# A change to a kernel

A Trainium2 kernel in raw Bass. Each change is traced through the code before it is run; then its result is given, and at the end why.

## The inputs

From the reference program:

~~~python
kernel_name = 'mk_seq_preln_d2_jaxref_r8_0d22b3'
~~~

The reference program's inputs, by name, type and shape:

~~~text
L0_attn_x: float32 [8, 512, 128]
L0_attn_Wq: float32 [128, 128]
L0_attn_Wk: float32 [128, 128]
L0_attn_Wv: float32 [128, 128]
L0_attn_Wbeta: float32 [128, 16]
L0_attn_Wg: float32 [128, 128]
L0_attn_Wout: float32 [128, 128]
L0_attn_ln_g: float32 [128]
L0_attn_ln_b: float32 [128]
L0_ffn_rw1: float32 [128, 512]
L0_ffn_rb1: float32 [512]
L0_ffn_rw2: float32 [512, 8]
L0_ffn_rb2: float32 [8]
L0_ffn_ew1: float32 [8, 128, 512]
L0_ffn_eb1: float32 [8, 512]
L0_ffn_ew2: float32 [8, 512, 128]
L0_ffn_eb2: float32 [8, 128]
L1_attn_ln_w: float32 [128]
L1_attn_ln_b: float32 [128]
L1_attn_Wq: float32 [128, 64]
L1_attn_Wk: float32 [128, 64]
L1_attn_Wv: float32 [128, 128]
L1_attn_gk_w1: float32 [128, 16]
L1_attn_gk_w2: float32 [16, 64]
L1_attn_gk_b2: float32 [64]
L1_attn_Wg: float32 [128, 128]
L1_attn_rms_w: float32 [8]
L1_attn_Wo: float32 [128, 128]
L1_attn_W1: float32 [128, 256]
L1_attn_b1: float32 [256]
L1_attn_W2: float32 [256, 128]
L1_attn_b2: float32 [128]
L1_ffn_router_w: float32 [128, 16]
L1_ffn_router_b: float32 [16]
L1_ffn_w1: float32 [16, 128, 256]
L1_ffn_b1: float32 [16, 256]
L1_ffn_w2: float32 [16, 256, 128]
L1_ffn_b2: float32 [16, 128]
~~~

## The kernel

This version passes the check below. Parts that the changes do not touch are left out, as marked.

~~~python
import concourse.bass as bass
from concourse import mybir
from contextlib import ExitStack
class Steps:
    def __init__(self, eng, sem):
        self.eng, self.sem, self.count = eng, sem, 0
    def done(self, ins):
        ins.then_inc(self.sem, 1)
        self.count += 1
        self.eng.wait_ge(self.sem, self.count)
def build(nc, I, out):
    f32, f16, i32, u32 = mybir.dt.float32, mybir.dt.float16, mybir.dt.int32, mybir.dt.uint32
# ... lines 13 to 15 left out
    MUL, ADD, SUB, MAX = ALU.mult, ALU.add, ALU.subtract, ALU.max
    B, T, C = I["L0_attn_x"].shape
    NT = T // 128
    TILES = B * NT
# ... lines 20 to 22 left out
    E0, TOP0, CAP, HC0 = 8, 2, 512, 4
    ROWS = E0 * CAP
# ... lines 25 to 27 left out
    SCALE = 1024.0
    bts = bass.ts
    ctx = ExitStack()
    with ctx:
        def sb(name, shape, dt=f32):
            return ctx.enter_context(nc.sbuf_tensor(name, shape, dt))
        def sem(name):
            return ctx.enter_context(nc.semaphore(name))
        resid = sb("resid", [128, TILES, C])
        A1 = sb("A1", [128, B * T])
        A23 = sb("A23", [128, 2 * B * T])
        A2, A3 = A23[:, 0:B * T], A23[:, B * T:2 * B * T]
# ... lines 40 to 43 left out
        def carve(k, n=1):
            return scratch[:, k * 1024:(k + n) * 1024]
# ... lines 46 to 54 left out
        spread = sb("spread", [8, B, 128])
# ... lines 56 to 58 left out
        epsc = sb("epsc", [128, 1])
# ... lines 60 to 69 left out
        eb2 = sb("eb2", [E0, C])
# ... lines 71 to 85 left out
        def bank(n, k=1):
            return PS[:, n, :] if k == 1 else PS[:, n:n + k, :]
        RW, ID, NOWHERE = C + 4, C, 16384
        YROWS = TOP0 * TILES * 128
        disp = nc.dram_tensor("disp", (ROWS, RW), f32).ap()
        y_rows = nc.dram_tensor("y_rows", (YROWS, C), f32).ap()
        HEAD = 4
        HID5 = (2, 3)
        def at(n, k=0):
            return n + (HEAD + 1 - k)
        SIGNALS = {
# ... lines 97 to 110 stand in the diff
        }
        signals = {n: sem(n) for v in SIGNALS.values() for n in v}
        def S(name):
            return signals[name]
        def start_signals(eng, who):
            for n in SIGNALS[who]:
                eng.sem_inc(S(n), HEAD)
        s_x = s_fetched = [sem(f"x_then_outputs_loaded{k}") for k in range(2)]
        X_LOADS = 16 * B // 2
        stage_done, s_w0, s_w, s_wm, s_out = (
            sem(n) for n in ("stage_done", "w0_loaded", "w_loaded", "experts_loaded", "out_written"))
        s_const, s_colsT, s_cols = sem("consts_ready"), sem("cols_transposed"), sem("cols_copied")
# ... lines 123 to 131 stand in the diff
        s_act = sem("act_steps8")
        s_pool = sem("pool_steps0")
        s_var, s_std = sem("token_variances"), sem("token_deviations")
        PAIRS = DK // 2
# ... lines 136 to 138 left out
        def stage_end(eng, k):
            eng.drain().then_inc(stage_done, 1)
            eng.wait_ge(stage_done, ended(k))
# ... lines 142 to 152 left out
            return v[:, :].rearrange("p (d t) -> p d t", t=T)
        sg0 = A4
        kR, qR, vR, bkR = by_row(A1), by_row(A2), by_row(A3), by_row(A5)
        kS, qS = by_row(A6), by_row(A7)
# ... lines 157 to 165 stand in the diff
        eo = A1[:, :].rearrange("p (n c) -> p n c", c=C)
        e0w1 = A6[:, :].rearrange("p (e h) -> p e h", e=E0)
        e0w2 = A7[:, :].rearrange("p (e i c) -> p e i c", e=E0, c=C)
        z = A1[:, :].rearrange("p (n c) -> p n c", c=C)
        v1, sg1 = A3, A4
        kq_hl = A2[:, :].bitcast(f16).rearrange("p (s n) -> p s n", s=2)
        gate = A5[:, 0:2048]
        gate_hl = A5[:, 2048:4096].bitcast(f16).rearrange("p (s n) -> p s n", s=2)
# ... lines 174 to 182 left out
        def halves(k):
            return [carve(k)[:, u * 512:(u + 1) * 512] for u in range(2)]
# ... lines 185 to 216 left out
        o_std = [carve(7)[:, 512 + NT * u:512 + NT * u + NT] for u in range(2)]
        x_mv = carve(7)[:, 520:520 + 2 * TILES].rearrange("p (n s) -> p n s", s=2)
        x_rstd = carve(7)[:, 584:584 + TILES]
        out_ids = carve(7)[:, 616:616 + TOP0 * TILES].bitcast(i32).rearrange("p (k n) -> p k n", k=TOP0)
# ... lines 221 to 231 left out
        hid11 = carve(10).rearrange("p (i t) -> p i t", i=2)
        xn12 = carve(9)[:, 0:512].rearrange("p (n c) -> p n c", c=C)
# ... lines 234 to 253 left out
        hid = [carve(2 * u + 2, 2).rearrange("p (i t) -> p i t", i=4) for u in range(2)]
# ... lines 255 to 272 left out
        picked = routing(96, 32, f16)
        oh5 = [v.rearrange("p (k n e) -> p k n e", k=TOP0, e=E0) for v in routing(128, 64)]
        id5 = [v.rearrange("p (k n) -> p k n", k=TOP0) for v in routing(192, 8)]
        lg5_T = carve(8)[0:E0, 512:1024]
        place = by_expert(carve(8)[:, 0:32])
        placed = carve(8)[:, 32:96].rearrange("p (k n e) -> p k n e", k=TOP0, e=E0)
# ... lines 279 to 285 stand in the diff
        block = ctx.enter_context(nc.Block())
        @block.sync
        def _(sp):
            xv = I["L0_attn_x"].rearrange("b (n p) c -> b p n c", p=128)
            for b in range(B):
                sp.dma_start(resid[:, b * NT:(b + 1) * NT, :], xv[b]).then_inc(s_x[b // (B // 2)], 16)
            for dst, name in ((w_b, "Wbeta"), (w_q, "Wq"), (w_k, "Wk"), (w_g, "Wg"), (w_v, "Wv")):
                sp.dma_start(dst[:, :], I["L0_attn_" + name]).then_inc(s_w0, 16)
            count = 0
            def load(dst, src):
                nonlocal count
                sp.dma_start(dst, src).then_inc(s_w, 16)
# ... lines 298 to 331 left out
            for b in range(B):
                rows_b = slice(H * b, H * b + H)
                sp.wait_ge(S("k_copied"), at(b))
                sp.dma_start(kR[rows_b], kS[:, b, :]).then_inc(s_kin, 16)
                sp.wait_ge(S("beta"), at(b))
                sp.dma_start(beta[rows_b, :], bS[0:H, b, :]).then_inc(s_bin, 16)
                sp.wait_ge(S("v_copied"), at(b))
                sp.dma_start(vR[rows_b], vS[:, b, :]).then_inc(s_vin, 16)
            sp.wait_ge(S("q_copied"), at(B - 1))
            for b in range(B):
                sp.dma_start(qR[H * b:H * b + H], qS[:, b, :]).then_inc(s_qin, 16)
            sp.wait_ge(stage_done, ended(1))
            for k in range(ROWS // 1024):
                sp.dma_start(disp[bts(k, 1024), :].rearrange("(p r) c -> p r c", p=128),
                             zeros[:, :].unsqueeze(1).to_broadcast([128, 8, RW])).then_inc(s_zeroed, 16)
            for k in range(YROWS // 1024):
                sp.dma_start(y_rows[bts(k, 1024), :].rearrange("(p r) c -> p r c", p=128),
                             zeros[:, 0:C].unsqueeze(1).to_broadcast([128, 8, C])).then_inc(s_zeroed, 16)
            sp.wait_ge(S("kk_pool"), at(KK_POOL - 1))
            for d in range(D):
                sp.wait_ge(S("o_row"), at(d))
                for b in range(2):
                    sp.dma_start(o0[d:128:D, bts(b, T)], vR[H * b:H * b + H, d, :]).then_inc(s_back[0], 16)
            for b in range(2, B):
                sp.dma_start(o0[:, bts(b, T)], vR[H * b:H * b + H]).then_inc(s_back[b // 2], 16)
            sp.wait_ge(stage_done, ended(3))
# ... lines 358 to 364 stand in the diff
            sp.wait_ge(s_eo, 16 * E0 * NT)
            sp.wait_ge(stage_done, ended(6))
            yv = y_rows.rearrange("(k n p) c -> k p n c", k=TOP0, p=128)
            for b in range(B):
                if b >= 2:
                    sp.wait_ge(s_fetched[b % 2], X_LOADS + 16 * TOP0 * (b // 2))
                for k in range(TOP0):
                    sp.dma_start(fetched[k][:, bts(b, NT), :], yv[k][:, bts(b, NT), :]).then_inc(s_fetched[b % 2], 16)
            sp.wait_ge(S("moe_added"), at(B - 1))
            sp.dma_start(e1w1[:, :].rearrange("p (e h) -> p e h", e=E1), I["L1_ffn_w1"].rearrange("e c h -> c e h")).then_inc(s_wm, 16)
            sp.dma_start(e1w2[:, :].rearrange("p (e i c) -> p e i c", e=E1, c=C),
                         I["L1_ffn_w2"].rearrange("e (i p) c -> p e i c", p=128)).then_inc(s_wm, 16)
            ov = out.rearrange("b (n p) c -> b p n c", p=128)
            for b in range(B):
                sp.wait_ge(S("m1_bias"), at(b))
                sp.wait_ge(S("m1_acc"), at(b * E1 + E1 - 1))
                sp.dma_start(ov[b], resid[:, b * NT:(b + 1) * NT, :]).then_inc(s_out, 16)
            sp.wait_ge(s_out, 16 * B)
        @block.gpsimd
        def _(pool):
# ... lines 385 to 449 left out
                        cut = (len(ahead) + 1) // 2
                        for m in (ahead[:cut] if p == 1 else ahead[cut:]):
                            decay_products(i + 1, m)
            stage_end(pool, 3)
            st.done(pool.iota(out_ids, pattern=[[TILES * 128, TOP0], [128, TILES]], base=0, channel_multiplier=1))
            def write_ids(b):
                if b >= RING5:
                    pool.wait_ge(s_scattered[b % RING5], 16 * TOP0 * NT)
# ... lines 458 to 464 stand in the diff
                pool.wait_ge(S("rows5"), at(b))
                pool.wait_ge(S("ids5"), at(b))
# ... lines 467 to 475 stand in the diff
            for b in range(B):
# ... lines 477 to 483 stand in the diff
                    pool.indirect_dma_start(out=y_rows[:, :], in_=eo[:, ex * NT + t, :], in_offset=None,
                                            out_offset=bass.IndirectOffsetOnAxis(
                                                ap=xd[:, ex * NT + t, ID:ID + 1].bitcast(i32), axis=0),
                                            bounds_check=YROWS - 1, oob_is_err=False).then_inc(s_eo, 16)
            stage_end(pool, 6)
# ... lines 489 to 494 left out
            def pair_sum(n):
                pool.wait_ge(S("r_prod"), at(n))
                pool.tensor_tensor(prod[n % 2][:, 0, :], prod[n % 2][:, 0, :], prod[n % 2][:, 1, :],
                                   ADD).then_inc(S("r_pair"), 1)
# ... lines 499 to 505 left out
            for b in range(B):
                pool.wait_ge(S("o1_sq"), at(b))
                pool.wait_ge(S("sg_silu"), at(b))
                pool.tensor_tensor(o1[:, bts(b, T)], o1[:, bts(b, T)], sg1[:, bts(b, T)], MUL).then_inc(S("og1"), 1)
            stage_end(pool, 9)
            def low_weights(k):
                pool.wait_ge(S("w_high"), at(k))
# ... lines 513 to 515 left out
            def add_up(c):
                xs = resid[:, bts(c, NT), :]
                pool.wait_ge(S("z_added"), at(c))
                st.done(pool.tensor_tensor(xs, xs, z[:, bts(c, NT), :], ADD))
                pool.tensor_tensor(xs, xs, bcast[:, 24:152].unsqueeze(1).to_broadcast([128, NT, C]),
                                   ADD).then_inc(S("x_b2"), 1)
# ... lines 522 to 526 left out
            for b in range(B):
                for e in range(E1):
                    n = b * E1 + e
                    pool.wait_ge(S("m1_high"), at(n))
# ... lines 531 to 536 left out
        def _(act):
# ... lines 538 to 567 left out
            A_(bcast[:, :], bank(7)[:, 0:152], ACT.Copy).then_inc(s_cols, 1)
            act.wait_ge(s_colsT, 2)
            A_(gk1T, bank(3)[0:16, 0:128], ACT.Copy).then_inc(s_cols, 1)
# ... lines 571 to 579 left out
            A_(nr[:, 0, :], bank(4), ACT.Sqrt).then_inc(s_nrm, 1)
            for b in range(B):
                act.wait_ge(S("p2_mm"), at(b))
                A_(resid[:, bts(b, NT), :].rearrange("p n c -> p (n c)"), bank(b % 2), ACT.Copy).then_inc(S("p2_copied"), 1)
# ... lines 584 to 587 left out
            A_(nr[:, 1, :], bank(5), ACT.Sqrt).then_inc(s_nrm, 1)
            for i in range(D):
                for j in range(D):
# ... lines 591 to 595 left out
                    A_(bank(n % 2), kk_pair(a, m)[:, max(i, j) % 2, :], ACT.Identity, scale=-1.0, bias=1.0).then_inc(S("r0_decay"), 1)
# ... lines 597 to 601 left out
            def deviation_o(b):
                act.wait_ge(S("o_var"), at(b))
                act.wait_ge(S("x_added"), at(b, 2))
                A_(o_std[b % 2], bank(7)[:, 0:NT], ACT.Sqrt, bias=epsc[:, 0:1]).then_inc(S("o_std"), 1)
            def deviation_x5(b):
                act.wait_ge(S("x_var"), at(b))
                A_(x_rstd[:, bts(b, NT)], x_mv[:, bts(b, NT), 1], ACT.Sqrt, bias=epsc[:, 0:1]).then_inc(S("x_std"), 1)
            def xT5_copy(b):
                u = b % 2
# ... lines 611 to 617 stand in the diff
                n = b * HC0 + h
                act.wait_ge(S("lgT5_mm"), at(b, 2))
                act.wait_ge(S("hid5_mm"), at(n))
                A_(hid[b % 2][:, h, :], bank(HID5[n % 2]), ACT.Relu,
                   bias=cols[:, RB1 + h:RB1 + h + 1]).then_inc(S("hid5"), 1)
            def lgT5_copy(b):
                act.wait_ge(S("lgT5_mm"), at(b))
                act.wait_ge(S("lg5_mm"), at(b, 1))
                A_(lg5_T, bank(5)[0:E0, :], ACT.Copy).then_inc(S("lg5_T"), 1)
# ... lines 627 to 632 left out
            for b in range(B):
                for h in range(HC0):
# ... lines 635 to 637 left out
                if b + 2 < B:
                    square_o(b + 2)
                lgT5_copy(b)
                if b + 1 < B:
# ... lines 642 to 667 stand in the diff
                A_(r7[:, 0, bts(b, NT)], v, ACT.Sqrt, bias=epsc[:, 0:1])
                A_(r7[:, 1, bts(b, NT)], v, ACT.Sqrt, scale=1.0 + EPS, bias=eps2[:, 0:1]).then_inc(S("x_std"), 1)
            def make_h(b):
                act.wait_ge(S("transposed"), 2 * B + at(b, 2))
                act.wait_ge(S("h_scalars"), at(b))
                for t in range(NT):
                    g = b * NT + t
                    last = A_(xn[b % 2][:, t, :], resid[:, g, :], ACT.Identity, scale=r7[:, 1, g:g + 1],
# ... lines 676 to 683 left out
            def stage7(b):
                half = slice(64 * (b % 2), 64 * (b % 2) + 64)
                act.wait_ge(S("kq_mm"), at(b))
                A_(kq_hl[:, 0, bts(b, T)], bank(6 + b % 2), ACT.Copy).then_inc(S("kq_high"), 1)
                act.wait_ge(S("v_mm7"), at(b))
                A_(v1[:, bts(b, T)], bank(2), ACT.Copy).then_inc(S("v_copied7"), 1)
# ... lines 690 to 692 left out
                A_(sg1[:, bts(b, T)], bank(3), ACT.Copy).then_inc(S("sg_7"), 1)
# ... lines 694 to 773 left out
            def gelu11(c, h):
                act.wait_ge(S("mlp_mm"), at(c, 1))
                act.wait_ge(S("hid11_mm"), at(2 * c + h))
                A_(hid11[:, h, :], bank(6), ACT.Gelu,
                   bias=cols[:, AB1 + h:AB1 + h + 1]).then_inc(S("hid11"), 1)
            def x_copies(c):
                act.wait_ge(S("tr12"), at(c))
                act.wait_ge(S("lg12_mm"), at(c, 1))
                A_(x_hl[:, bass.ds(c * (2 * T), T)], bank(6), ACT.Copy).then_inc(S("x_high"), 1)
                A_(xT12, bank(6), ACT.Copy).then_inc(S("xs12"), 1)
            def exponentials(c):
                act.wait_ge(S("lg_less"), at(c))
                A_(exp_P, lg_P, ACT.Exp).then_inc(S("lg_exp"), 1)
            def coefficients_transposed(b):
                act.wait_ge(S("m1_cT_mm"), at(b))
                act.wait_ge(S("m1_bias_mm"), at(b, 1))
                A_(cT, bank(6)[0:E1, :], ACT.Copy).then_inc(S("m1_cT"), 1)
            def deviation_z(c):
                act.wait_ge(S("z_stats"), at(c))
                A_(std_z[:, bts(c, NT)], mv_z[:, bts(c, NT), 1], ACT.Sqrt, bias=epsc[:, 0:1]).then_inc(S("z_std"), 1)
# ... lines 794 to 807 left out
            def all_experts(b, last_batch):
                for e in range(E1):
                    n = b * E1 + e
                    act.wait_ge(S("m1_low"), at(n, 2))
                    for h in range(HC1):
                        act.wait_ge(S("m1_hid_mm"), at(n * HC1 + h))
                        A_(h_full[e % 2][:, h * T:(h + 1) * T], bank((e * HC1 + h) % 4), ACT.Gelu, scale=1.0 / SCALE,
                           bias=cols[:, MB1 + e * HC1 + h:MB1 + e * HC1 + h + 1]).then_inc(S("m1_hid"), 1)
                    act.wait_ge(S("m1_hid"), at(n * HC1 + HC1 - 1))
                    act.wait_ge(S("m1_out_mm"), at(n, 4))
                    A_(h_high[e % 4], h_full[e % 2], ACT.Copy).then_inc(S("m1_high"), 1)
# ... lines 819 to 831 stand in the diff
                all_experts(b, False)
            all_experts(B - 1, True)
            act.drain().then_inc(stage_done, 1)
        @block.vector
        def _(dve):
            V = nc.vector
            TT, TS, STT = V.tensor_tensor, V.tensor_scalar, V.scalar_tensor_tensor
# ... lines 839 to 842 left out
            def norm_scalars(st, n):
# ... lines 844 to 849 left out
                STT(out=var[:, :], in0=var[:, :], scalar=1.0 / C, in1=tmpb[:, :], op0=MUL, op1=ADD).then_inc(s_var, 1)
# ... lines 851 to 859 left out
            for half in range(2):
                dve.wait_ge(s_x[half], 16 * (B // 2))
                with dve.Fori(half * (B // 4), (half + 1) * (B // 4)) as i:
                    for u in range(2):
                        tile_stats(resid, 2 * i + u).then_inc(S("stats"), 1)
# ... lines 865 to 916 left out
            def read(n):
# ... lines 918 to 921 left out
                TT(p_ring[n % 2], bank(2 + 2 * (n % 2), 2), qR[:, 2 * p:2 * p + 2, :], MUL).then_inc(S("r0_prod"), 1)
            def row_out(i):
                dve.wait_ge(S("r0_acc"), at(i * HALF + HALF - 1))
                TT(vR[:, i, :], bank(6 + i % 2), nr[:, 1, :], MUL).then_inc(S("o_row"), 1)
# ... lines 926 to 938 left out
            def gate_o(b):
                dve.wait_ge(S("o_sq"), at(b))
                dve.wait_ge(S("proj_o"), at(b, 2))
                TT(yg5[b % 2], bank(0), sg0[:, bts(b, T)], MUL).then_inc(S("yg5"), 1)
# ... lines 943 to 949 left out
            def add_o(b):
                u = b % 2
                dve.wait_ge(S("o_std"), at(b))
                links.done(V.reciprocal(o_std[u], o_std[u]))
                dve.wait_ge(S("proj_o"), at(b))
                for t in range(NT):
                    g = b * NT + t
                    last = STT(out=resid[:, g, :], in0=bank(4)[:, t * C:(t + 1) * C], scalar=o_std[u][:, t:t + 1],
                               in1=resid[:, g, :], op0=MUL, op1=ADD)
# ... lines 959 to 961 left out
            def normalise5(b):
                dve.wait_ge(S("ids5"), at(b))
                dve.wait_ge(S("x_std"), at(b))
# ... lines 965 to 971 stand in the diff
                TT(lg5[u], bank(6)[:, 0:NT * E0].rearrange("p (n e) -> p n e", e=E0),
                   bcast[:, 0:E0].unsqueeze(1).to_broadcast([128, NT, E0]), ADD).then_inc(S("lg5_added"), 1)
                dve.wait_ge(S("lg5_added"), at(b))
                for t in range(NT):
                    last = V.max(top5[u][:, t, :], lg5[u][:, t, :])
                links.done(last)
                V.tensor_copy(top0[:, :, bts(b, NT)], top5[u][:, :, 0:TOP0].rearrange("p n k -> p k n"))
# ... lines 979 to 984 left out
                TT(by_expert(picked[u][:, 0:NT * E0]), oh5[u][:, 0], oh5[u][:, 1], ADD).then_inc(S("picked"), 1)
            def place_picks(b, u):
# ... lines 987 to 989 left out
                TT(carry, carry, bank(6)[:, 64:64 + E0], ADD).then_inc(S("placed"), 1)
# ... lines 991 to 997 left out
                TT(slot_to[:, :, bts(b, NT)], row, over_cap, ADD).then_inc(S("slots"), 1)
# ... lines 999 to 1004 left out
            for b in range(B):
# ... lines 1006 to 1009 left out
                if b + 2 < B:
                    gate_o(b + 2)
                route(b, b % 2)
# ... lines 1013 to 1032 stand in the diff
                for k in range(TOP0):
                    for t in range(NT):
                        g = b * NT + t
                        last = STT(out=resid[:, g, :], in0=fetched[k][:, g, :], scalar=coef0[:, k, g:g + 1],
                                   in1=resid[:, g, :], op0=MUL, op1=ADD)
                    if k < TOP0 - 1:
                        links.done(last)
# ... lines 1040 to 1051 stand in the diff
            def kq_low(b, u):
                dve.wait_ge(S("kq_high"), at(b))
                c = bts(b, T)
                TT(kq_hl[:, 1, c], bank(6 + u), kq_hl[:, 0, c], SUB).then_inc(S("kq_low"), 1)
            def gates(m):
                dve.wait_ge(S("gate_ln"), at(m))
                STT(out=gb[m % GA], in0=gate[:, bts(m, T)], scalar=0.0, in1=ga[m % GA], op0=ALU.min,
                    op1=SUB).then_inc(S("gate_log"), 1)
            def gates_low(m):
                c = bts(m, T)
# ... lines 1062 to 1069 stand in the diff
                if b + 3 < B:
# ... lines 1071 to 1076 stand in the diff
            def scan(n):
                dve.wait_ge(S("r_c"), at(n))
                dve.wait_ge(S("r1_e"), at(n))
                dve.wait_ge(S("r_prod"), at(n, 1))
                for j in range(2):
                    last = V.tensor_tensor_scan(out=state[:, j, :], data0=bank(2 + j), data1=cbuf[n % 2][:, j, :],
                                                initial=0.0, op0=MUL, op1=ADD)
                last.then_inc(S("r_scanned"), 1)
            def read_out(n):
# ... lines 1086 to 1088 left out
                TT(prod[n % 2], bank(4, 2), state, MUL).then_inc(S("r_prod"), 1)
# ... lines 1090 to 1102 left out
            def gate_y(b):
# ... lines 1104 to 1106 left out
                STT(out=yg[:, bts(b, T)], in0=o1[:, bts(b, T)], scalar=cols[:, RMSW:RMSW + 1], in1=bank(u),
                    op0=MUL, op1=MUL).then_inc(S("yg1_ready"), 1)
            def add_z(b):
                dve.wait_ge(S("proj_o1"), at(b))
                zs = z[:, bts(b, NT), :]
                TT(zs, zs, bank(4 + b % 2).rearrange("p (n c) -> p n c", c=C), ADD).then_inc(S("z_added"), 1)
# ... lines 1113 to 1119 left out
            def stats_z(c):
                stats_of(z, c, c, mv_z[:, bts(c, NT), :]).then_inc(S("z_stats"), 1)
# ... lines 1122 to 1185 left out
            dve.wait_ge(S("sg_silu"), at(B - 1))
# ... lines 1187 to 1189 left out
            dve.wait_ge(S("z_added"), at(0))
# ... lines 1191 to 1194 left out
            dve.wait_ge(S("z_added"), at(1))
# ... lines 1196 to 1217 left out
            def accumulate(b, e):
# ... lines 1219 to 1221 left out
                for t in range(NT):
                    g = b * NT + t
                    last = STT(out=resid[:, g, :], in0=bank(4 + e % 2)[:, t * C:(t + 1) * C],
                               scalar=coef[:, t, e:e + 1], in1=resid[:, g, :], op0=MUL, op1=ADD)
                last.then_inc(S("m1_acc"), 1)
            def all_experts(b, next_batch, batch_beyond):
                for e in range(E1):
# ... lines 1229 to 1253 stand in the diff
                        xs = resid[:, bts(b, NT), :]
                        dve.wait_ge(S("m1_acc"), at(b * E1 + e))
                        TT(xs, xs, bank(6).rearrange("p (n c) -> p n c", c=C), ADD).then_inc(S("m1_bias"), 1)
                        dve.wait_ge(S("m1_bias"), at(b))
                dve.wait_ge(S("m1_acc"), at(b * E1 + E1 - 1))
                if next_batch:
                    st.done(V.tensor_copy(coef, coef_next))
            for b in range(B):
                all_experts(b, b + 1 < B, b + 2 < B)
            dve.drain().then_inc(stage_done, 1)
        @block.tensor
        def _(pe):
            def mm(o, l, r, start=True, stop=True):
                return nc.tensor.matmul(o, l, r, start=start, stop=stop)
            def tile(v, t):
                return v[:, t * 128:(t + 1) * 128]
            def transposes(dst, src):
                for t in range(NT):
                    last = nc.tensor.transpose(tile(dst, t), src[:, t, :], ident[:, :])
                return last
# ... lines 1274 to 1285 left out
            def stage1(b, u, first, last, i):
# ... lines 1287 to 1289 left out
                for n, w, free, done in ((2, w_q, "q_copied", "proj_q"), (3, w_k, "k_copied", "proj_k"),
# ... lines 1291 to 1293 left out
                    mm(bank(n)[0:H, :] if w is w_b else bank(n), w[:, :], xT[u]).then_inc(S(done), 1)
# ... lines 1295 to 1299 left out
            mm(bank(7)[:, 0:152], ones[0:1, :], brow[:, :]).then_inc(s_colsT, 1)
            nc.tensor.transpose(bank(3)[0:16, 0:128], u_gk1[:, :], ident[:, :]).then_inc(s_colsT, 1)
            pe.wait_ge(s_cols, 2)
            mm(bank(2)[:, 0:64], gk1T, u_gk2[:, :]).then_inc(s_colsT, 1)
# ... lines 1304 to 1329 left out
            def centre(b):
# ... lines 1331 to 1334 left out
                mm(bank(0), center[:, :], o0[:, bts(b, T)]).then_inc(S("centred"), 1)
            def variance_o(b):
                pe.wait_ge(S("o_sq"), at(b))
                pe.wait_ge(S("o_std"), at(b, 1))
                for t in range(NT):
                    last = mm(bank(7)[:, t:t + 1], tile(sq5[b % 2], t), meancol[:, :])
                last.then_inc(S("o_var"), 1)
            def project0(b):
                pe.wait_ge(S("yg5"), at(b))
                pe.wait_ge(S("x_added"), at(b, 1))
                tokens_out(bank(4), yg5[b % 2], w_og[:, :]).then_inc(S("proj_o"), 1)
# ... lines 1346 to 1352 stand in the diff
                N = NT * E0
                mm(bank(6)[:, 32:32 + N], tri[:, :], picked[u][:, 0:N], stop=False)
                for t in range(1, NT):
                    mm(bank(6)[:, 32 + t * E0:32 + N], ones16[:, :], picked[u][:, 0:N - t * E0], start=False, stop=t == NT - 1)
                for t in range(NT):
                    last = mm(bank(6)[:, 64:64 + E0], ones16[:, :], picked[u][:, t * E0:(t + 1) * E0],
                              start=t == 0, stop=t == NT - 1)
                last.then_inc(S("counts"), 1)
            def router_hidden(b, heads):
                pe.wait_ge(S("xT_copied"), B + at(b))
                for h in heads:
                    n = b * HC0 + h
                    pe.wait_ge(S("hid5"), at(n, 2))
                    mm(bank(HID5[n % 2]), tile(w_r1, h), xT[b % 2]).then_inc(S("hid5_mm"), 1)
            def router_logits_T(b):
                pe.wait_ge(S("hid5"), at(b * HC0 + HC0 - 1))
                pe.wait_ge(S("lg5_T"), at(b, 1))
# ... lines 1370 to 1372 left out
            def router_logits(b):
                pe.wait_ge(S("lg5_T"), at(b))
# ... lines 1375 to 1385 left out
            for b in range(B):
# ... lines 1387 to 1395 left out
                if b + 2 < B:
                    variance_o(b + 2)
                router_logits(b)
# ... lines 1399 to 1404 stand in the diff
                pe.wait_ge(S("xdT"), at(e, 2))
# ... lines 1406 to 1430 stand in the diff
                if e < E0 - 2:
                    transpose_rows(e + 2)
                outputs0(e)
            stage_end(pe, 6)
# ... lines 1435 to 1439 left out
            def stage7(b):
# ... lines 1441 to 1443 left out
                mm(bank(6 + u), u_kq[:, :, :].rearrange("p s n -> p (s n)"), xT[u]).then_inc(S("kq_mm"), 1)
                pe.wait_ge(S("v_copied7"), at(b, 1))
                mm(bank(2), u_v[:, :], xT[u]).then_inc(S("v_mm7"), 1)
# ... lines 1447 to 1449 left out
                mm(bank(3), u_g[:, :], xT[u]).then_inc(S("g_mm7"), 1)
                pe.wait_ge(S("gk_copied"), at(b, 1))
                mm(bank(5)[64 * u:64 * u + 64, :], u_gk, xT[u]).then_inc(S("gk_mm"), 1)
# ... lines 1453 to 1463 left out
            def decays(n):
                b = n // PAIRS
                pe.wait_ge(S("gate_low"), at(b // 2))
# ... lines 1467 to 1471 left out
            def sum_up(n):
                b, p = n // PAIRS, n % PAIRS
                pe.wait_ge(S("r_pair"), at(n))
                if p == 0:
                    pe.wait_ge(S("o1_sq"), at(b, 1))
# ... lines 1477 to 1509 left out
            def hidden11(c, h):
                if h == 0:
                    pe.wait_ge(S("xT_copied"), 3 * B + at(c))
                pe.wait_ge(S("hid11"), at(2 * c + h, 1))
                mm(bank(6), tile(u_1, h), hT11).then_inc(S("hid11_mm"), 1)
            def outputs11(c):
                pe.wait_ge(S("hid11"), at(2 * c + 1))
# ... lines 1517 to 1521 left out
            def transpose12(c):
                pe.wait_ge(S("mlp_added"), at(c))
                pe.wait_ge(S("xn12"), at(c))
                transposes(bank(6), xn12).then_inc(S("tr12"), 1)
            def logits12(c):
                pe.wait_ge(S("xs12"), at(c))
                pe.wait_ge(S("x_low"), at(c))
# ... lines 1529 to 1548 left out
            spread_norm(7)
            project1(6)
            project1(7)
            transpose12(0)
# ... lines 1553 to 1559 stand in the diff
                    n = (b * E1 + e) * HC1 + h
                    pe.wait_ge(S("m1_hid"), at(n, 4))
                    w = slice((e * HC1 + h) * 128, (e * HC1 + h) * 128 + 128)
                    for k, (sw, sx) in enumerate(PARTS):
                        last = mm(bank((e * HC1 + h) % 4), w1_hl[:, sw, w], x_hl[:, bass.ds(b * (2 * T) + sx * T, T)],
                                  start=k == 0, stop=k == len(PARTS) - 1)
# ... lines 1566 to 1582 left out
            def all_experts(b, last_batch):
                for e in range(E1):
# ... lines 1585 to 1587 left out
                        hidden1(b + 1, e + AHEAD - E1)
                    outputs1(b, e)
                    if not last_batch:
                        if e == 0:
# ... lines 1592 to 1604 stand in the diff
                            pe.wait_ge(S("m1_bias"), at(b, 1))
                        else:
                            pe.wait_ge(S("lg12_added"), at(b + 1))
                        coefficients_transposed(b)
                    if e == 14:
                        pe.wait_ge(S("m1_cT"), at(b))
# ... lines 1611 to 1616 left out
            pe.drain().then_inc(stage_done, 1)
# ... lines 1618 to 1641 left out
~~~

## The check

Each version is built for the chip and then run in the instruction-level simulator with its race detector on. The run must end, and the outputs must be finite and agree with the reference within bounds. A version can fail by a data race, a semaphore race, a deadlock, NaN or inf, wrong values, a read of memory that it has not written, or a refusal by the build. The simulator fills memory that was never written with NaN and refuses most reads of bytes that still belong to an earlier tile.

## Change 1, to the kernel above

~~~diff
--- before.py
+++ after.py
@@ -97,14 +97,14 @@
             "pool": ["kk_pool", "r0_c", "m1_low", "r_c", "r_pair", "ids5", "x_b2", "w_low", "og1"],
             "act": ["xT_copied", "q_copied", "k_copied", "beta", "sgm1", "sq_head",
                     "r0_decay", "r_coef", "p2_copied", "o_sq", "o_std", "x_std",  "hid5",
-                    "rows5", "lg5_T", "xdT", "m0_hid",  "m1_cT", "m1_hid", "m1_high",
+                    "rows5", "lg5_T", "m0_hid",  "m1_cT", "m1_hid", "m1_high",
                     "xn7",  "kq_high", "v_copied7", "gk_copied", "sg_7", "gate_ln", "gate_high",
-                    "o1_sq", "sg_silu",   "hid11", "w_high", "lg_exp", "z_std",
+                    "o1_sq", "sg_silu",   "hid11", "w_high", "lg_exp", "z_std", "e0_high", "xd_high", "m0_high",
                     "xs12", "x_high"],
             "dve": ["stats", "xn", "v_copied", "sg_1", "bk_ready", "kk_dve", "r0_scanned", "r0_prod", "o_row", "r_scanned", "r_prod",
                     "yg5", "x_added", "x_var",  "lg5_added", "picked", "placed", "slots", "eo", "moe_added",
                     "m1_bias", "m1_acc", "h_scalars", "kq_low", "gate_log",
-                    "gate_low", "yg1_ready", "z_added",   "mlp_added", "xn12", "x_low", "lg12_added", "lg_less", "z_stats"],
+                    "gate_low", "yg1_ready", "z_added",   "mlp_added", "xn12", "e0_low", "m0_low", "xdT", "x_low", "lg12_added", "lg_less", "z_stats"],
             "pe": ["transposed", "proj_q", "proj_k", "proj_b", "proj_g", "proj_v", "ss_head", "r0_acc", "r_q", "r_acc", "p2_mm", "centred", "o_var", "proj_o",  "hid5_mm", "lgT5_mm", "lg5_mm", "counts", "trd",
                    "m0_hid_mm", "m0_out_mm", "m1_cT_mm", "m1_hid_mm", "m1_out_mm", "m1_bias_mm",  "kq_mm", "v_mm7", "g_mm7", "gk_mm", "r1_k", "r1_e",
                    "rms_mm", "rms_spread", "proj_o1",  "hid11_mm", "mlp_mm", "tr12", "lg12_mm"],
@@ -123,9 +123,9 @@
         s_nrm = sem("norms")
         s_kin, s_bin, s_vin, s_qin = (sem(f"{n}_by_head") for n in ("k", "beta", "v", "q"))
         s_diff, s_exp = sem("logits_less_largest"), sem("their_exp")
-        s_eb2_mm, s_eb2 = sem("eb2_spread"), sem("eb2_copied")
+        s_eb2_mm = sem("eb2_spread")
         s_zeroed, s_eo = sem("rows_cleared"), sem("outputs_scattered")
-        s_scattered = [sem(n) for n in ("first_tokens_scattered", "tokens_scattered")]
+        s_scattered = [sem(n) for n in ("first_tokens_scattered", "tokens_scattered", "last_tokens_scattered")]
         s_back = s_disp = [sem(f"o_by_token_then_disp{k}") for k in range(E0 // 2)]
         s_wo = sem("w_o_scaled")
         s_dve = sem("dve_steps")
@@ -157,9 +157,10 @@
         beta = nr[:, 2, :]
         o0 = A1
         RING5 = 7
-        rows5 = [A23[:, 2 * NT * RW * u:2 * NT * RW * (u + 1)].rearrange("p (k n c) -> p k n c", k=TOP0, c=RW)
+        RING_AT = 2 * B * T - RING5 * 2 * NT * RW
+        rows5 = [A23[:, RING_AT + 2 * NT * RW * u:RING_AT + 2 * NT * RW * (u + 1)].rearrange("p (k n c) -> p k n c", k=TOP0, c=RW)
                  for u in range(RING5)]
-        rows5_int = [A23[:, 2 * NT * RW * u:2 * NT * RW * (u + 1)].bitcast(i32).rearrange("p (k n c) -> p k n c", k=TOP0, c=RW)
+        rows5_int = [A23[:, RING_AT + 2 * NT * RW * u:RING_AT + 2 * NT * RW * (u + 1)].bitcast(i32).rearrange("p (k n c) -> p k n c", k=TOP0, c=RW)
                      for u in range(RING5)]
         eb2_rep = A4[:, 0:E0 * C].rearrange("p (e c) -> p e c", c=C)
         xd = A45[:, 2 * B * T - E0 * NT * RW:2 * B * T].rearrange("p (n c) -> p n c", c=RW)
@@ -279,7 +280,12 @@
         pos, clipped, over_cap, row = (carve(8)[:, 96 + 8 * k:104 + 8 * k].rearrange("p (k n) -> p k n", k=TOP0)
                                        for k in range(4))
         carry = carve(8)[:, 128:136]
-        xdT = halves(0)
+        xd_hl = [v.bitcast(f16).rearrange("p (s t) -> p s t", s=2) for v in halves(0)]
+        hid_full = halves(1) + halves(6)
+        hid_hl = [carve(2 * u + 2, 2).bitcast(f16).rearrange("p (s i t) -> p s i t", s=2, i=4) for u in range(2)]
+        e0_hl1 = A2[:, :].bitcast(f16).rearrange("p (e s n) -> p e s n", e=E0, s=2)
+        e0_hl2 = A3[:, :].bitcast(f16).rearrange("p (e s n) -> p e s n", e=E0, s=2)
+        PARTS = ((0, 0), (0, 1), (1, 0))
         r7 = carve(7)[:, 688:688 + 2 * TILES].rearrange("p (s n) -> p s n", s=2)
         nm7 = carve(7)[:, 752:752 + TILES]
         fetched = [v[:, :].rearrange("p (n c) -> p n c", c=C) for v in (A6, A7)]
@@ -358,7 +364,8 @@
             sp.dma_start(e0w1, I["L0_ffn_ew1"].rearrange("e c h -> c e h")).then_inc(s_wm, 16)
             sp.dma_start(e0w2, I["L0_ffn_ew2"].rearrange("e (i p) c -> p e i c", p=128)).then_inc(s_wm, 16)
             sp.wait_ge(s_scattered[0], 16 * TOP0 * NT)
-            sp.wait_ge(s_scattered[1], 16 * TOP0 * NT * (B - 1))
+            sp.wait_ge(s_scattered[1], 16 * TOP0 * NT * (B - 2))
+            sp.wait_ge(s_scattered[2], 16 * TOP0 * NT)
             dv = disp.rearrange("(n p) c -> p n c", p=128)
             for k in range(E0 // 2):
                 sp.dma_start(xd[:, bts(k, 2 * NT), :], dv[:, bts(k, 2 * NT), :]).then_inc(s_disp[k], 16)
@@ -458,7 +465,7 @@
                 elif b == RING5 // 2:
                     for k in range(B // 2):
                         pool.wait_ge(s_back[k], BACK[k])
-                pool.tensor_copy(rows5_int[b % RING5][:, :, :, ID], out_ids[:, :, bts(b, NT)]).then_inc(S("ids5"), 1)
+                pool.tensor_copy(rows5_int[(b - 1) % RING5][:, :, :, ID], out_ids[:, :, bts(b, NT)]).then_inc(S("ids5"), 1)
             def scatter(b):
                 pool.wait_ge(S("slots"), at(b))
                 pool.wait_ge(S("xn"), B + at(b))
@@ -467,9 +474,9 @@
                 for t in range(NT):
                     for k in range(TOP0):
                         g = b * NT + t
-                        pool.indirect_dma_start(out=disp[:, :], in_=rows5[b % RING5][:, k, t, :], in_offset=None,
+                        pool.indirect_dma_start(out=disp[:, :], in_=rows5[(b - 1) % RING5][:, k, t, :], in_offset=None,
                                                 out_offset=bass.IndirectOffsetOnAxis(ap=slot_to[:, k, g:g + 1], axis=0),
-                                                bounds_check=ROWS - 1, oob_is_err=False).then_inc(s_scattered[min(b, 1)], 16)
+                                                bounds_check=ROWS - 1, oob_is_err=False).then_inc(s_scattered[0 if b == 0 else 2 if b == B - 1 else 1], 16)
             for b in range(RING5):
                 write_ids(b)
             pool.wait_ge(s_zeroed, 16 * ((ROWS + YROWS) // 1024))
@@ -477,7 +484,7 @@
                 scatter(b)
                 if b == RING5 - 4:
                     write_ids(B - 1)
-            stage_end(pool, 5)
+            pool.sem_inc(stage_done, 1)
             for ex in range(E0):
                 for t in range(NT):
                     pool.wait_ge(S("eo"), at(ex * NT + t))
@@ -611,7 +618,7 @@
                 act.wait_ge(S("transposed"), B + at(b))
                 act.wait_ge(S("hid5_mm"), at(b * HC0 + HC0 - 1, 2 * HC0))
                 A_(xT[u], bank(1), ACT.Copy).then_inc(S("xT_copied"), 1)
-                r = rows5[b % RING5]
+                r = rows5[(b - 1) % RING5]
                 act.wait_ge(S("ids5"), at(b))
                 A_(r[:, 1, :, 0:C], r[:, 0, :, 0:C], ACT.Copy).then_inc(S("rows5"), 1)
             def relu5(b, h):
@@ -642,26 +649,45 @@
                     xT5_copy(b + 1)
                 if b + 2 < B:
                     deviation_o(b + 2)
-            stage_end(act, 5)
+            def weights0_high(k):
+                hl, w = ((e0_hl1, e0w1), (e0_hl2, e0w2.rearrange("p e i c -> p e (i c)")))[k // 4]
+                two = slice(2 * (k % 4), 2 * (k % 4) + 2)
+                A_(hl[:, two, 0, :], w[:, two, :], ACT.Copy, scale=SCALE).then_inc(S("e0_high"), 1)
             act.wait_ge(s_diff, 1)
             A_(tmpb[:, :], tmpa[:, :], ACT.Exp).then_inc(s_exp, 1)
-            def xdT_copy(e):
+            act.wait_ge(s_wm, 32)
+            act.wait_ge(s_scattered[0], 16 * TOP0 * NT)
+            act.wait_ge(s_scattered[1], 16 * TOP0 * NT * (B - 2))
+            for k in range(6):
+                weights0_high(k)
+            stage_end(act, 5)
+            def xd_high(e):
                 act.wait_ge(S("trd"), at(e))
-                A_(xdT[e % 2], bank(e % 2), ACT.Copy).then_inc(S("xdT"), 1)
+                A_(xd_hl[e % 2][:, 0, :], bank(e % 2), ACT.Copy).then_inc(S("xd_high"), 1)
             def hidden0(e):
                 act.wait_ge(S("m0_out_mm"), at(e * NT + NT - 1, 2 * NT))
                 for h in range(HC0):
                     n = e * HC0 + h
+                    act.wait_ge(S("m0_low"), at(n, 4))
                     act.wait_ge(S("m0_hid_mm"), at(n))
-                    A_(hid[e % 2][:, h, :], bank(2 + h), ACT.Relu,
+                    A_(hid_full[n % 4], bank(2 + h), ACT.Relu, scale=1.0 / SCALE,
                        bias=cols[:, EB1 + n:EB1 + n + 1]).then_inc(S("m0_hid"), 1)
-            xdT_copy(0)
-            xdT_copy(1)
+                    if h < 2:
+                        act.wait_ge(S("m0_hid"), at(n))
+                        A_(hid_hl[e % 2][:, 0, h, :], hid_full[n % 4], ACT.Copy).then_inc(S("m0_high"), 1)
+            xd_high(0)
+            xd_high(1)
             for e in range(E0):
                 hidden0(e)
                 if e < E0 - 2:
-                    xdT_copy(e + 2)
+                    xd_high(e + 2)
+                if e == 0:
+                    act.wait_ge(s_scattered[2], 16 * TOP0 * NT)
+                    weights0_high(6)
+                if e == 1:
+                    weights0_high(7)
             stage_end(act, 6)
+            A_(nm7[:, 0:1], epsc[:, 0:1], ACT.Sqrt)
             def deviations(b):
                 act.wait_ge(S("x_var"), B + at(b))
                 v = x_mv[:, bts(b, NT), 1]
@@ -819,13 +845,13 @@
                     if not last_batch:
                         if e == 3:
                             hT11_copy(b + 1)
-                        if e == 5:
+                        if e == 4:
                             gelu11(b + 1, 0)
                         if e == 6:
                             gelu11(b + 1, 1)
-                        if e == 12:
+                        if e == 13:
                             x_copies(b + 1)
-                        if e == 14:
+                        if e == 15:
                             exponentials(b + 1)
                 coefficients_transposed(b)
             with act.Fori(0, B - 1) as b:
@@ -965,7 +991,7 @@
                 links.done(V.reciprocal(x_rstd[:, bts(b, NT)], x_rstd[:, bts(b, NT)]))
                 for t in range(NT):
                     g = b * NT + t
-                    last = TS(rows5[b % RING5][:, 0, t, 0:C], resid[:, g, :], x_mv[:, g, 0:1], x_rstd[:, g:g + 1], SUB, MUL)
+                    last = TS(rows5[(b - 1) % RING5][:, 0, t, 0:C], resid[:, g, :], x_mv[:, g, 0:1], x_rstd[:, g:g + 1], SUB, MUL)
                 last.then_inc(S("xn"), 1)
             def route(b, u):
                 dve.wait_ge(S("lg5_mm"), at(b))
@@ -1013,20 +1039,61 @@
                 if b + 2 < B:
                     add_o(b + 2)
             place_picks(B - 1, 1)
-            stage_end(dve, 5)
             TT(tmpa[:, :], top0[:, 1, :], top0[:, 0, :], SUB).then_inc(s_diff, 1)
             dve.wait_ge(s_eb2_mm, 1)
-            V.tensor_copy(eb2_rep, bank(6, 2).rearrange("p k (e c) -> p (k e) c", c=C)).then_inc(s_eb2, 1)
+            st.done(V.tensor_copy(eb2_rep, bank(6, 2).rearrange("p k (e c) -> p (k e) c", c=C)))
+            def weights0_low(k):
+                hl, w = ((e0_hl1, e0w1), (e0_hl2, e0w2.rearrange("p e i c -> p e (i c)")))[k // 4]
+                two = slice(2 * (k % 4), 2 * (k % 4) + 2)
+                dve.wait_ge(S("e0_high"), at(k))
+                STT(out=hl[:, two, 1, :], in0=w[:, two, :], scalar=SCALE, in1=hl[:, two, 0, :],
+                    op0=MUL, op1=SUB).then_inc(S("e0_low"), 1)
+            for k in range(6):
+                weights0_low(k)
             dve.wait_ge(s_exp, 1)
             st.done(TS(tmpa[:, :], tmpb[:, :], 1.0, None, ADD))
             st.done(V.reciprocal(tmpa[:, :], tmpa[:, :]))
             st.done(TT(tmpb[:, :], tmpb[:, :], tmpa[:, :], MUL))
             TT(coef0[:, 0, :], keep[:, 0, :], tmpa[:, :], MUL)
             TT(coef0[:, 1, :], keep[:, 1, :], tmpb[:, :], MUL)
-            dve.wait_ge(s_eb2, 1)
-            for n in range(E0 * NT):
+            stage_end(dve, 5)
+            def xd_low(e):
+                dve.wait_ge(S("xd_high"), at(e))
+                TT(xd_hl[e % 2][:, 1, :], bank(e % 2), xd_hl[e % 2][:, 0, :], SUB).then_inc(S("xdT"), 1)
+            def hidden0_low(e, h):
+                n = e * HC0 + h
+                high, low = hid_hl[e % 2][:, 0, h, :], hid_hl[e % 2][:, 1, h, :]
+                dve.wait_ge(S("m0_out_mm"), at(e * NT + NT - 1, 2 * NT))
+                if h < 2:
+                    dve.wait_ge(S("m0_high"), at(2 * e + h))
+                else:
+                    dve.wait_ge(S("m0_hid"), at(n))
+                    st.done(V.tensor_copy(high, hid_full[n % 4]))
+                TT(low, hid_full[n % 4], high, SUB).then_inc(S("m0_low"), 1)
+            def outputs0(n):
                 dve.wait_ge(S("m0_out_mm"), at(n))
-                TT(eo[:, n, :], bank(6 + n % 2)[:, 0:C], eb2_rep[:, n // NT, :], ADD).then_inc(S("eo"), 1)
+                STT(out=eo[:, n, :], in0=bank(6 + n % 2)[:, 0:C], scalar=1.0 / SCALE, in1=eb2_rep[:, n // NT, :],
+                    op0=MUL, op1=ADD).then_inc(S("eo"), 1)
+            xd_low(0)
+            xd_low(1)
+            for h in range(HC0):
+                hidden0_low(0, h)
+            for e in range(E0):
+                if e < E0 - 1:
+                    hidden0_low(e + 1, 0)
+                    hidden0_low(e + 1, 1)
+                if e < E0 - 2:
+                    xd_low(e + 2)
+                outputs0(e * NT)
+                if e < E0 - 1:
+                    hidden0_low(e + 1, 2)
+                outputs0(e * NT + 1)
+                if e < E0 - 1:
+                    hidden0_low(e + 1, 3)
+                outputs0(e * NT + 2)
+                outputs0(e * NT + 3)
+                if e in (1, 2):
+                    weights0_low(5 + e)
             stage_end(dve, 6)
             def combine(b):
                 dve.wait_ge(s_fetched[b % 2], X_LOADS + 16 * TOP0 * (b // 2 + 1))
@@ -1040,12 +1107,13 @@
                 last.then_inc(S("moe_added"), 1)
                 dve.wait_ge(S("moe_added"), at(b))
                 token_stats(b).then_inc(S("x_var"), 1)
-            def make_z(b):
+            def scalars7(b):
                 dve.wait_ge(S("x_std"), B + at(b))
                 ts = bts(b, NT)
                 links.done(V.reciprocal(r7[:, :, ts], r7[:, :, ts]))
                 STT(out=nm7[:, ts], in0=x_mv[:, ts, 0], scalar=-1.0, in1=r7[:, 1, ts], op0=MUL,
                     op1=MUL).then_inc(S("h_scalars"), 1)
+            def make_z(b):
                 for t in range(NT):
                     g = b * NT + t
                     TS(z[:, g, :], resid[:, g, :], x_mv[:, g, 0:1], r7[:, 0, g:g + 1], SUB, MUL)
@@ -1062,8 +1130,10 @@
                 dve.wait_ge(S("gate_high"), at(m))
                 TT(gate_hl[:, 1, c], gate[:, c], gate_hl[:, 0, c], SUB).then_inc(S("gate_low"), 1)
             combine(0)
+            scalars7(0)
             combine(1)
             make_z(0)
+            scalars7(1)
             combine(2)
             make_z(1)
             for b in range(B):
@@ -1071,6 +1141,7 @@
                     combine(b + 3)
                 kq_low(b, b % 2)
                 if b + 2 < B:
+                    scalars7(b + 2)
                     make_z(b + 2)
             gates(0)
             gates_low(0)
@@ -1229,25 +1300,25 @@
                     accumulate(b, e)
                     if b == 0 and e < B - 2:
                         stats_z(e + 2)
-                    if b == 0 and e == 9:
+                    if b == 0 and e == 10:
                         dve.wait_ge(S("z_stats"), at(B - 1))
                         inverse_deviation(mv_z[:, 2 * NT:, 1], r_z[:, 2 * NT:], rz_P[:, 2 * NT:])
-                    if batch_beyond and e == (9 if b else 10):
+                    if batch_beyond and e == (10 if b else 11):
                         normalise11(b + 2)
                     if next_batch:
-                        if e == 6:
+                        if e == 7:
                             add_mlp(b + 1)
-                        if e == 7:
+                        if e == 8:
                             inverse_deviation(mv_x[:, :, 1], r_x, rx_P)
-                        if e == 8:
+                        if e == 9:
                             normalise12(b + 1)
-                        if e == 10:
+                        if e == 11:
                             split_x(b + 1)
-                        if e == 11:
+                        if e == 12:
                             route_logits(b + 1)
-                        if e == 13:
+                        if e == 14:
                             route_largest(b + 1)
-                        if e == 14:
+                        if e == 15:
                             route_weights(b + 1)
                     if e == 14:
                         dve.wait_ge(S("m1_bias_mm"), at(b))
@@ -1346,7 +1417,7 @@
             def transpose5(b):
                 pe.wait_ge(S("xn"), B + at(b))
                 pe.wait_ge(S("xT_copied"), B + at(b, 1))
-                transposes(bank(1), rows5[b % RING5][:, 0, :, 0:C]).then_inc(S("transposed"), 1)
+                transposes(bank(1), rows5[(b - 1) % RING5][:, 0, :, 0:C]).then_inc(S("transposed"), 1)
             def count_picks(b, u):
                 pe.wait_ge(S("picked"), at(b))
                 pe.wait_ge(S("placed"), at(b, 1))
@@ -1399,6 +1470,11 @@
                 if b + 2 < B:
                     project0(b + 2)
             count_picks(B - 1, 1)
+            pe.wait_ge(S("o_std"), at(B - 1))
+            pe.wait_ge(S("slots"), at(B - 1))
+            for e in range(E0):
+                last = mm(tile(bank(6 + e // 4), e % 4), spread[:, e, :], eb2[:, :])
+            last.then_inc(s_eb2_mm, 1)
             stage_end(pe, 5)
             def transpose_rows(e):
                 pe.wait_ge(s_disp[e // 2], BACK[e // 2] + 16)
@@ -1406,25 +1482,26 @@
                 transposes(bank(e % 2), xd[:, bts(e, NT), 0:C]).then_inc(S("trd"), 1)
             def hidden0(e):
                 pe.wait_ge(S("xdT"), at(e))
+                pe.wait_ge(S("e0_low"), at(e // 2))
                 for h in range(HC0):
                     pe.wait_ge(S("m0_hid"), at(e * HC0 + h, HC0))
-                    mm(bank(2 + h), e0w1[:, e, h * 128:(h + 1) * 128], xdT[e % 2]).then_inc(S("m0_hid_mm"), 1)
+                    for k, (sw, sx) in enumerate(PARTS):
+                        last = mm(bank(2 + h), tile(e0_hl1[:, e, sw, :], h), xd_hl[e % 2][:, sx, :],
+                                  start=k == 0, stop=k == len(PARTS) - 1)
+                    last.then_inc(S("m0_hid_mm"), 1)
             def outputs0(e):
-                pe.wait_ge(S("m0_hid"), at(e * HC0 + HC0 - 1))
+                pe.wait_ge(S("m0_low"), at(e * HC0 + HC0 - 1))
+                pe.wait_ge(S("e0_low"), at(4 + e // 2))
                 for t in range(NT):
                     pe.wait_ge(S("eo"), at(e * NT + t, 2))
-                    for h in range(HC0):
-                        last = mm(bank(6 + t % 2)[:, 0:C], tile(hid[e % 2][:, h, :], t), e0w2[:, e, h, :],
-                                  start=h == 0, stop=h == HC0 - 1)
+                    for k, (sh, sw) in enumerate(PARTS):
+                        for h in range(HC0):
+                            last = mm(bank(6 + t % 2)[:, 0:C], tile(hid_hl[e % 2][:, sh, h, :], t), tile(e0_hl2[:, e, sw, :], h),
+                                      start=k == 0 and h == 0, stop=k == len(PARTS) - 1 and h == HC0 - 1)
                     last.then_inc(S("m0_out_mm"), 1)
-            for e in range(E0):
-                last = mm(tile(bank(6 + e // 4), e % 4), spread[:, e, :], eb2[:, :])
-            last.then_inc(s_eb2_mm, 1)
-            pe.wait_ge(s_wm, 32)
             transpose_rows(0)
             transpose_rows(1)
             hidden0(0)
-            pe.wait_ge(s_eb2, 1)
             for e in range(E0):
                 if e < E0 - 1:
                     hidden0(e + 1)
@@ -1553,7 +1630,6 @@
             logits12(0)
             pe.wait_ge(S("z_added"), at(B - 1))
             pe.wait_ge(S("w_low"), at(B - 1))
-            PARTS = ((0, 0), (0, 1), (1, 0))
             AHEAD = 3
             def hidden1(b, e):
                 for h in range(HC1):
@@ -1592,13 +1668,13 @@
                             transpose11(b + 1)
                         if e == 2:
                             hidden11(b + 1, 0)
-                        if e == 3:
+                        if e == 4:
                             hidden11(b + 1, 1)
-                        if e == 5:
+                        if e == 6:
                             outputs11(b + 1)
-                        if e == 9:
+                        if e == 10:
                             transpose12(b + 1)
-                        if e == 11:
+                        if e == 12:
                             logits12(b + 1)
                     if e == 13:
                         if last_batch:
~~~

### Trace

1. Hunks in order.
- SIGNALS: "xdT" moves from act to dve; new "e0_high", "xd_high", "m0_high" (act), "e0_low", "m0_low" (dve).
- `s_eb2` goes; `s_scattered` gets a third semaphore.
- The `rows5` ring moves to `RING_AT` in A23.
- New views: `xd_hl` (carve 0), `hid_full` (carve 1, 6), `hid_hl` (carve 2-5), `e0_hl1` = A2, `e0_hl2` = A3.
- SP waits on three scatter semaphores before loading `xd`.
- Pool: slot `(b - 1) % RING5`; the last batch signals `s_scattered[2]`; `stage_end(pool, 5)` becomes `sem_inc(stage_done, 1)`.
- ACT: weight high parts before `stage_end(act, 5)`; `xd_high`, new `hidden0`; one extra Sqrt into `nm7`; layer-1 calls shifted.
- DVE: `stage_end(dve, 5)` moves down; low parts; `scalars7` split from `make_z`; layer-1 calls shifted.
- PE: `eb2` matmuls into banks 6, 7 move before `stage_end(pe, 5)`; three-part matmuls; layer-1 calls shifted.

2. Sizes. `project1(7)` and RING5 = 7 point to B = 8; `hid[..][:, h, :]` holds 512 columns, so T = 512, NT = 4, C = 128, RW = 132. A23 has 8192 columns; a slot is 2·4·132 = 1056. RING_AT = 8192 − 7392 = 800. Slot u spans 800 + 1056u: slot 5 is 6080-7136, slot 6 is 7136-8192. Batch 0 takes slot 6, batches 1-6 slots 0-5, batch 7 slot 6 again.

3. Is slot 6 free for batch 7? `write_ids(7)` waits `s_scattered[7 % 7]` ≥ 32, the eight scatters of batch 0, which alone increment that semaphore. Closed. Counts: batches 1-6 give 16·8·6 on `s_scattered[1]`, matching `(B - 2)`; batch 7 gives 128 on `[2]`. Correction: 16·2·4 = 128, so the wait above is 128, not 32.

4. Do the ids hit live `vR` (A3 = columns 4096-8192)? `write_ids(0)` now writes columns from 7136, inside A3, while the `s_back` waits stand only at `b == RING5 // 2` = 3. Before the change batches 0-2 used columns 0-3168, all in A2, and batch 3 (3168-4224) was the first to touch A3, hence the wait at b = 3. After: batches 1, 2 use 800-2912, batch 3 uses 2912-3968 (A2), but batch 0 uses 7136-8192 in A3, written before any `s_back` wait.

5. Who reads those bytes? `vR = by_row(A3)` is "p (d t)", with D = 4096/512 = 8. Column 7136 + 128 = 7264 is A3 offset 3168, row d = 6; the ids of slot 6 stand at 7264 + 132j up to 8188, rows 6 and 7. SP reads them: for b = 0, 1 `vR[H*b:H*b+H, d, :]` after `o_row` at(d), and for b = 2..7 `dma_start(o0[:, bts(b, T)], vR[H * b:H * b + H])`, signalling `s_back[b // 2]`. The last of these DMAs are issued after `o_row` at(D − 1), and SP then goes to `wait_ge(stage_done, ended(3))` without waiting for `s_back`.

6. What precedes the pool's write? `stage_end(pool, 3)`, the iota, then `write_ids(0)`: `b >= RING5` is false, `b == 3` is false, so the `tensor_copy` to `rows5_int[6][:, :, :, ID]` runs on all 128 partitions at once. Does stage 3's end imply the back-DMAs are complete? SP does not increment `stage_done` in the printed lines. The line 2 `p2_mm` stage and the contents of stage 3 for PE are left out; `centre(b)` reads `o0` and its waits (lines 1331-1334) are left out, and they belong to stage 5 by their neighbours. The pool's `decay_products` loop ends at `stage_end(pool, 3)`, so stage 3 is the recurrence that produces `o_row`; the back-DMAs start only at the very end of it. The explicit `s_back` wait at b = 3 is the printed line that guards A3, and it comes after the write for batch 0. The Trainium skill, "DMA: Bandwidth & Descriptors", states that only the full completion count says a DMA is done. So the pool's write of ids into rows 6-7 of `vR` is unordered with the DMA reads of `vR`: a write-after-read race, and corrupted `o0` values where the write lands first.

7. Does anything else order it? `normalise5(0)` waits on "ids5" and so inherits the pool's knowledge; the DVE write of slot 6 comes after `x_std`(0), which descends from `centre(0)` and at most `s_back[0]` as far as printed lines show, so it too is exposed against `s_back[1..3]`. The pool's write is earlier, and has no chain at all. One reservation: the `for k in range(B // 2)` waits sit under an `elif` printed in full, so no unseen branch for b = 0 lies in between; the lines 385-449 precede the stage end and cannot wait for DMAs issued after the last `o_row` unless they wait on `s_back`, which is not printed.

8. Weight split. `weights0_high(k)` and `weights0_low(k)`, k = 0..5, together write A2 whole and A3 experts 0-3: A3 offsets 0-2048, columns up to 6144. Slot 5 ends at 7136 (batch 6, scattered by `s_scattered[1]` ≥ 768); slot 6 begins at 7136, untouched until k = 6 covers 6144-7168, behind `s_scattered[2]`. The scatter of b waits "xn" and "rows5"; PE's `transpose5` is covered on ACT by "transposed". Closed by those waits.

9. Deadlock in stage 5? ACT waits for scatters of batches 1-6 before its stage end; pool needs only "slots", "xn", "rows5", "ids5". DVE needs `s_eb2_mm`; PE needs "slots" at(7), from `place_picks(B - 1, 1)` just before. No cycle. Banks 6, 7: PE waits "o_std" and "slots" before overwriting; the DVE copy finishes by `st.done` before the stage end.

10. Stage 6. PE `outputs0(4)` needs "e0_low" at(6), issued on DVE after e = 1; `outputs0(6)` needs at(7), after e = 2; ACT gives high 6, 7 after e = 0, 1. `hidden0_low(e + 1, 0)` waits `m0_out_mm` of expert e − 1, which needs "eo" from iteration e − 1, already issued. `hid_full[n % 4]` reuse is held by "m0_low" at(n, 4). `xd_hl` reuse: ACT `xd_high(e + 2)` follows its waits on "m0_hid_mm" for expert e. Bank e % 2: PE waits "xdT" at(e, 2), now from DVE, after both readers. All f16 writes go to SBUF.

11. The Sqrt into `nm7[:, 0:1]` is followed by "x_std" on ACT, which `scalars7(0)` awaits before its own write. The shifted layer-1 calls depend on waits partly left out; ACT `gelu11(b+1, 0)` at e = 4 precedes PE `hidden11(b+1, 1)` at e = 4, and `x_copies` at 13, `exponentials` at 15 use ACT's expert index, which runs ahead of DVE's; no cycle shows.

12. Weighing. The fault of steps 4-7 is met right after stage 3, on every schedule for a detector that follows ordering, ahead of all later changes. Forecast: a data race between `write_ids(0)` into slot 6 and the back-DMAs reading `vR`; wrong values are the second possibility.

Verdict before the run: it fails with a data race (chance of passing: 14 in 100).

### Result

The version failed with a data race.

~~~text
RaceCondition: Single-core race (core 0)
WRITE(A23) without proper synchronization with prior op READ(A23) that updates o_by_token_then_disp0 to 208, but this WRITE only waited on o_by_token_then_disp0 >= 0. The prior op is SDMA packets on HWDGE queue of SP (qSPDynamicHW) engines 0,1,2,3,4,5,6,7,8,9,10,11,12,13,14,15 (#98 on engine 0).
Prior Instruction I-184 :  SP DMACopy wait:S[o_row]>=11 out=[dt.float32@A1_set+24576:[[32768, 16], [1, 512]]] in=[dt.float32@A23_set+7168:[[8192, 16], [1, 512]]] queue=qSPDynamicHW mode=Copy oob_is_err=True cce_op=AluOpType.bypass single_packet=False ant_dge_precooked=False  update:S[o_by_token_then_disp0]+=16
Current Instruction I-402 :  PL TensorCopy wait:S[pool_steps0]>=3 out=[dt.int32@A23_set+7264:[[8192, 128], [132, 8]]] in=[dt.int32@scratch_set+7784:[[11264, 128], [32, 2], [1, 4]]]  update:S[ids5]++1
~~~

## Trying a fix

Steps 4 to 6 found it. I-184 reads `vR` row 6, columns 7168-7679, raising `s_back[0]` to 208; I-402, `write_ids(0)`, writes from 7264. `(b - 1) % RING5` set it off. The wait must precede the first id write; moving it keeps the layout.

~~~diff
--- before.py
+++ after.py
@@ -463,5 +463,5 @@
                 if b >= RING5:
                     pool.wait_ge(s_scattered[b % RING5], 16 * TOP0 * NT)
-                elif b == RING5 // 2:
+                elif b == 0:
                     for k in range(B // 2):
                         pool.wait_ge(s_back[k], BACK[k])
~~~

The pool now waits for all four `s_back` counts before batch 0; later batches follow in pool order, and the DVE and ACT writes of the slot follow "ids5". The back DMAs need only signals raised before the pool leaves stage 3, so no cycle arises. Later loads on the shared semaphores follow the scatters. The main risk is a second fault hidden in stage 6 or the shifted layer-1 calls; their printed waits look closed. Chance of passing: 80 in 100.

The patched version passed the check.

The run confirms the cause: with the wait moved to `elif b == 0:` the check passes, though the patched version was not run on a chip. The patch cures the fault and keeps the slot numbering. It orders a little more than this race needs: the ids of batches 1 and 2, whose slots lie in A2, now wait as well; batch 3 already did. Renumbering the ring so that batch 0 stays in A2 would not do alone: batch 7 reuses batch 0's slot, and `weights0_high` writes A2 without a wait on `s_scattered[2]`. The argument above that no cycle arises rests in part on left-out lines, `ended` and parts of stage 3 among them; the passing run met no deadlock.

## Why change 1 failed

The rule, from the Trainium skill, "DMA: Bandwidth & Descriptors", is that only the full semaphore count shows a DMA finished. Before the change batches 0 to 2 stayed in A2, and the `s_back` waits in `write_ids` came just before batch 3, the first to enter A3. The change puts batch 0 in slot 6, inside A3, and its ids are written before those waits. On a chip the ids could therefore overwrite words of `vR` before they are copied to `o0` (not run).

The trace in hindsight. Step 4 decided it, with step 5's column arithmetic. Step 6 is false in "the back-DMAs start only at the very end of it": those for b = 0, 1 follow each row's `o_row` at(d). Steps 6 and 7 rested in part on left-out pool and `centre` lines; the message settles that the pool's write had no wait on that DMA. The DVE write that step 7 suspected follows "ids5", so in the patched version it is ordered too. Step 9 is false in "pool needs only": the pool also waits on `s_back`, `s_zeroed` and `s_scattered[0]`. Step 11's "runs ahead of DVE's" rests on left-out waits; the patched version leaves those calls as change 1 made them and passes.

To carry over. When a ring of slots carved over a reused buffer is shifted or renumbered, recompute each trip's columns and check that a wait tied to one fixed trip, here on the DMAs still reading the old contents, comes before the first trip that enters those bytes.
